# A change to a kernel

A Trainium2 kernel in raw Bass. Each change is traced through the code before it is run; then its result is given, and at the end why.

## The inputs

The reference program's inputs, by name, type and shape:

~~~text
x: float32 [3125, 64]
src: int32 [103125]
dst: int32 [103125]
edge_attr_64: float32 [103125, 64]
edge_attr_9: float32 [103125, 9]
L0_gnn_W_l: float32 [64, 64]
L0_gnn_b_l: float32 [64]
L0_gnn_W_r: float32 [64, 64]
L0_gnn_gamma: float32 [64]
L0_gnn_beta: float32 [64]
L1_gnn_W: float32 [64, 64]
L1_gnn_b: float32 [64]
L2_gnn_Wq: float32 [64, 128]
L2_gnn_Cqk: float32 [64, 9, 128]
L2_gnn_Cv: float32 [64, 9, 128]
L2_gnn_k_w1: float32 [64, 64]
L2_gnn_k_b1: float32 [64]
L2_gnn_k_w2: float32 [64, 128]
L2_gnn_k_b2: float32 [128]
L2_gnn_v_w1: float32 [64, 64]
L2_gnn_v_b1: float32 [64]
L2_gnn_v_w2: float32 [64, 128]
L2_gnn_v_b2: float32 [128]
L2_gnn_W_out: float32 [128, 64]
L2_gnn_W_self: float32 [64, 64]
L2_gnn_gamma: float32 [64]
L2_gnn_beta: float32 [64]
L3_gnn_W_msg: float32 [128, 64]
L3_gnn_b_msg: float32 [64]
L3_gnn_W_upd: float32 [128, 64]
L3_gnn_b_upd: float32 [64]
~~~

## The kernel

This version passes the check below. Parts that the changes do not touch are left out, as marked.

~~~python
from contextlib import ExitStack
import concourse.bass as bass
from concourse import mybir
F32 = mybir.dt.float32
F32R = mybir.dt.float32r
BF16 = mybir.dt.bfloat16
I32 = mybir.dt.int32
ALU = mybir.AluOpType
ACT = mybir.ActivationFunctionType
AX_X = mybir.AxisListType.X
P = 128
D = 64
N = 3125
E = 103125
TG = 4
GE = TG * P
G = 2 * (-(-E // (2 * GE)))
T = G * TG
EP = T * P
NB = 26
NP = NB * P
PADN = 3200
NC = 8
CW = NP // NC
S_SH = 9
KC = 5
H = 8
DH = 16
HD = H * DH
EPS = 1e-5
DST_SCALE = 2.0 ** 113
LOWEST = -1e38
assert PADN + P <= NP and PADN >= N and NC * CW == NP and CW <= 512
class Phase:
    sems = []
    def __init__(self, nc, ctx, name):
        self.nc, self.ctx, self.name = nc, ctx, name
    def sem(self, name):
        handle = self.nc.alloc_semaphore(f"{self.name}_{name}")
        self.sems.append(handle)
        return handle
    def sb(self, name, shape, dt=F32):
        return self.ctx.enter_context(self.nc.sbuf_tensor(f"{self.name}_{name}", shape, dt))
    def ps(self, name, shape):
        return self.ctx.enter_context(self.nc.psum_tensor(f"{self.name}_{name}", shape, F32))
def recycle(nc):
    nc.clear_and_free_semaphores(Phase.sems)
    Phase.sems.clear()
    nc.all_engine_barrier()
def setup(nc, dram, sb):
    with ExitStack() as ctx:
# ... lines 52 to 66 left out
        before = ph.sb("before", [1, 1])
# ... lines 68 to 71 left out
        paths = {name: ph.sb(name, [P, KC, HD]) for name in ("L2_Cqk", "L2_Cv")}
# ... lines 73 to 100 left out
        def _(sp):
            for to, frm in loads:
                sp.dma_start(to, frm).then_inc(loaded, 16)
            sp.wait_ge(scaled_done, 2)
            sp.dma_start(dram["dst_scaled"][1:1 + EP].rearrange("(p t) -> p t", p=P), line_scaled[:]).then_inc(scaled_out, 16)
            sp.dma_start(dram["dst_scaled"][0:1].rearrange("(p t) -> p t", p=1), before[:]).then_inc(scaled_out, 16)
            sp.wait_ge(scaled_out, 32)
# ... lines 108 to 129 left out
        def _(dve):
# ... lines 131 to 135 left out
            for k, name in enumerate(("L2_Cqk", "L2_Cv")):
                dve.tensor_copy(sb[name + "_hi"][:], paths[name][:]).then_inc(split, 1)
                dve.wait_ge(split, k + 1)
                dve.tensor_tensor(sb[name + "_lo"][:], paths[name][:], sb[name + "_hi"][:].bitcast(F32), ALU.subtract)
            dve.tensor_scalar(line_scaled[:], line_cur[:], DST_SCALE, None, ALU.mult).then_inc(scaled_done, 1)
            dve.memset(before[:], -DST_SCALE).then_inc(scaled_done, 1)
            dve.tensor_scalar(tmp_i[:], sb["src_i"][:, 0:T], 7, None, ALU.logical_shift_right).then_inc(step, 1)
# ... lines 143 to 153 left out
            for k in range(2):
                cols = slice(k * half, (k + 1) * half)
                dve.tensor_tensor(sb["dst_local"][:, cols], dst_f[:, cols], base_ps[:, k, 0:half],
                                  ALU.subtract).then_inc(tables_done, 1)
                dve.tensor_scalar(sb["node_of_part"][:, cols], base_ps[:, k, 0:half], sb["iota_col"][:, 0:1],
                                  DST_SCALE, ALU.add, ALU.mult).then_inc(tables_done, 1)
        @block.tensor
        def _(pe):
            pe.wait_ge(step, 2)
            pe.wait_ge(dst_float, 1)
            half = T // 2
            for k in range(2):
                mm = nc.tensor.matmul(base_ps[:, k, 0:half], first_row[:], dst_f[:, k * half:(k + 1) * half],
                                      start=True, stop=True)
            mm.then_inc(base_bcast, 1)
def window_bases(nc, engine, sb, first_tile):
    return nc.values_load_multi_w_load_instructions(
        sb["dst_i"][0:1, bass.ds(first_tile, TG)], engines=[engine], min_val=0, max_val=PADN,
        skip_runtime_bounds_check_because="dst holds node numbers below N, and PADN")[1]
def sum_loop(nc, name, dram_table, sb, acc, counts):
    M = D + 1 if counts else D
    with ExitStack() as ctx:
# ... lines 176 to 197 left out
        @block.scalar
        def _(act):
            def stage(g, n, p, first):
                if not first:
                    act.wait_ge(rows_in[p], 64 * n)
                nc.scalar.copy(idx[p][:], sb["src_i"][:, bass.ds(TG * g, TG)]).then_inc(idx_ready[p], 1)
            for p in range(2):
                stage(p, 0, p, True)
            with act.Fori(1, G // 2) as n:
                for p in range(2):
                    stage(2 * n + p, n, p, False)
# ... lines 209 to 211 left out
            def gather(g, n, p, first):
                pool.wait_ge(idx_ready[p], n + 1)
                if not first:
                    pool.wait_ge(sums_ready, g - 1)
                pool.sem_inc(pool_go, 1)
                for t in range(TG):
                    pool.indirect_dma_start(
                        rows[p][:, t, 0:D], None, dram_table,
                        bass.IndirectOffsetOnAxis(ap=idx[p][:, t:t + 1], axis=0)).then_inc(rows_in[p], 16)
# ... lines 221 to 249 left out
            def add(g, p):
                bases = window_bases(nc, mybir.EngineType.DVE, sb, TG * g)
                for t in range(TG):
                    base = bases[t]
                    if t == 0:
                        dve.wait_ge(sums_ready, g + 1)
                    if not (isinstance(g, int) and g == 0 and t == 0):
                        dve.wait_ge(added, TG * g + t)
                    dve.tensor_tensor(acc[0:M, bass.ds(base, P)], acc[0:M, bass.ds(base, P)], sums[p][0:M, t, :],
                                      ALU.add).then_inc(added, 1)
# ... lines 260 to 301 left out
            def _(sp):
                sp.wait_ge(hist_copied, 1)
                sp.dma_start(dram_deg_of(sb), sb["out_deg"][:]).then_inc(sb["deg_out_sem"], 16)
                sp.wait_ge(sb["deg_out_sem"], 16)
def dram_deg_of(sb):
    return sb["dram_out_deg"].rearrange("(a b) -> a b", a=NB)
def chunks(ps, rows=D):
    return ps[0:rows, :, 0:CW]
def nodes(t, rows=D):
    return t[0:rows, :].rearrange("p (c w) -> p c w", c=NC)
def node_products(nc, ps, terms, rows=D):
    for c in range(NC):
        for k, (w, x) in enumerate(terms):
            mm = nc.tensor.matmul(ps[0:rows, c, 0:CW], w, x[:, c * CW:(c + 1) * CW],
                                  start=(k == 0), stop=(k == len(terms) - 1))
    return mm
def count_reciprocals(nc, sb):
    with ExitStack() as ctx:
# ... lines 320 to 325 left out
        def _(sp):
            sp.dma_start(deg[:], sb["dram_out_deg"].partition_broadcast(D)).then_inc(deg_in, 16)
        @block.tensor
        def _(pe):
            node_products(nc, ps, [(sb["cnt_spread"][:], sb["acc"][0:D + 1, :])]).then_inc(spread, 1)
        @block.vector
        def _(dve):
            dve.wait_ge(spread, 1)
            dve.tensor_scalar(nodes(sb["rec_in"]), chunks(ps), 1.0, None, ALU.max).then_inc(step, 1)
            dve.wait_ge(deg_in, 16)
            dve.tensor_scalar(deg[:], deg[:], 1.0, None, ALU.max).then_inc(step, 1)
            dve.wait_ge(step, 2)
            dve.reciprocal(sb["rec_in"][:], sb["rec_in"][:]).then_inc(rec_done, 1)
            dve.reciprocal(deg[:], deg[:]).then_inc(src_rec, 1)
        @block.scalar
        def _(act):
            act.wait_ge(rec_done, 1)
            nc.scalar.activation(sb["rsqrt_in"][:], sb["rec_in"][:], ACT.Sqrt).then_inc(step, 1)
            act.wait_ge(src_rec, 1)
            nc.scalar.activation(sb["rsqrt_out"][:], deg[:], ACT.Sqrt).then_inc(step, 1)
def node_linear(nc, name, sb, acc, factor, terms, bias, out, relu=False):
    with ExitStack() as ctx:
# ... lines 348 to 353 left out
        def _(dve):
            dve.tensor_tensor(agg[:], acc[0:D, :], factor[:], ALU.mult).then_inc(scaled, 1)
        @block.tensor
        def _(pe):
            pe.wait_ge(scaled, 1)
            node_products(nc, ps, [(w, agg[:] if x is None else x) for w, x in terms]).then_inc(summed, 1)
        @block.scalar
        def _(act):
            act.wait_ge(summed, 1)
            nc.scalar.activation(nodes(out), chunks(ps), ACT.Relu if relu else ACT.Identity,
                                 bias=bias[:, 0:1]).then_inc(done, 1)
def batch_norm(nc, name, sb, h, gamma, beta, relu):
    with ExitStack() as ctx:
# ... lines 367 to 373 left out
        def _(dve):
            dve.tensor_reduce(total, h[:, 0:N], AX_X, ALU.add).then_inc(step, 1)
            dve.wait_ge(step, 1)
            dve.tensor_scalar(mean, total, 1.0 / N, None, ALU.mult).then_inc(step, 1)
            dve.wait_ge(step, 2)
            dve.tensor_scalar(h[:], h[:], mean, None, ALU.subtract).then_inc(step, 1)
            dve.wait_ge(step, 3)
            dve.tensor_tensor(sq[:], h[:, 0:N], h[:, 0:N], ALU.mult).then_inc(step, 1)
            dve.wait_ge(step, 4)
            dve.tensor_reduce(sqsum, sq[:], AX_X, ALU.add).then_inc(step, 1)
            dve.wait_ge(step, 5)
            dve.tensor_scalar(var, sqsum, 1.0 / N, EPS, ALU.mult, ALU.add).then_inc(var_done, 1)
            dve.wait_ge(std_done, 1)
            dve.reciprocal(rstd, std).then_inc(step, 1)
            dve.wait_ge(step, 6)
            dve.tensor_tensor(scale, rstd, gamma[:], ALU.mult).then_inc(affine, 1)
        @block.scalar
        def _(act):
            act.wait_ge(var_done, 1)
            nc.scalar.activation(std, var, ACT.Sqrt).then_inc(std_done, 1)
            act.wait_ge(affine, 1)
            nc.scalar.activation(h[:], h[:], ACT.Relu if relu else ACT.Identity, bias=beta[:, 0:1],
                                 scale=scale).then_inc(std_done, 1)
def add_layer_norm(nc, name, sb, x, h):
    with ExitStack() as ctx:
# ... lines 399 to 405 left out
        def _(dve):
            dve.tensor_tensor(x[:], x[:], h[:], ALU.add).then_inc(sum_done, 1)
            dve.wait_ge(mean_done, 1)
            dve.tensor_tensor(nodes(x), nodes(x), chunks(ps), ALU.subtract).then_inc(step, 1)
            dve.wait_ge(step, 1)
            dve.tensor_tensor(sq[:], x[:], x[:], ALU.mult).then_inc(sq_done, 1)
            dve.wait_ge(var_done, 1)
            dve.tensor_scalar(nodes(sq), chunks(ps), EPS, None, ALU.add).then_inc(step, 1)
            dve.wait_ge(std_done, 1)
            dve.reciprocal(sq[:], sq[:]).then_inc(step, 1)
            dve.wait_ge(step, 3)
            dve.tensor_tensor(x[:], x[:], sq[:], ALU.mult).then_inc(done, 1)
        @block.tensor
        def _(pe):
            pe.wait_ge(sum_done, 1)
            node_products(nc, ps, [(sb["mean_mat"][:], x)]).then_inc(mean_done, 1)
            pe.wait_ge(sq_done, 1)
            node_products(nc, ps, [(sb["mean_mat"][:], sq)]).then_inc(var_done, 1)
        @block.scalar
        def _(act):
            act.wait_ge(step, 2)
            nc.scalar.activation(sq[:], sq[:], ACT.Sqrt).then_inc(std_done, 1)
def write_rows(nc, name, sb, x, terms, width, outs, factor=None, bias=None):
    with ExitStack() as ctx:
# ... lines 430 to 438 left out
        def _(dve):
            if factor is None:
                dve.tensor_copy(xs[:], x[:]).then_inc(scaled, 1)
            else:
                dve.tensor_tensor(xs[:], x[:], factor[:], ALU.mult).then_inc(scaled, 1)
            for r, blocks in enumerate(rounds):
                dve.wait_ge(made, r + 1)
# ... lines 446 to 448 left out
                if bias is None:
                    dve.tensor_copy(dst, src).then_inc(copied, 1)
                else:
                    nc.vector.tensor_copy(dst[:, :, 0:D], src[:, :, 0:D])
                    dve.tensor_tensor(dst[:, :, D:2 * D], src[:, :, D:2 * D],
                                      bias[:].unsqueeze(1).to_broadcast([P, k, D]), ALU.add).then_inc(copied, 1)
        @block.tensor
        def _(pe):
            pe.wait_ge(scaled, 1)
            for r, blocks in enumerate(rounds):
                if r >= 2:
                    pe.wait_ge(copied, r - 1)
                for b in blocks:
                    at = (b - blocks[0]) * width
                    for col, w in terms:
                        o = ps[:, r % 2, at + col:at + col + (D if w is None else w.shape[1])]
                        if w is None:
                            mm = nc.tensor.transpose(o, xs[:, b * P:(b + 1) * P], sb["ident"][0:D, 0:D])
                        else:
                            mm = nc.tensor.matmul(o, xs[:, b * P:(b + 1) * P], w, start=True, stop=True)
                mm.then_inc(made, 1)
        @block.sync
        def _(sp):
            sp.wait_ge(copied, len(rounds))
            n = 0
            for to, col, w in outs:
                full = to.shape[0] // P
                sp.dma_start(to[0:full * P, :].rearrange("(b p) f -> p b f", p=P),
                             rows[:, 0:full, col:col + w]).then_inc(out_sem, 16)
                n += 16
                if to.shape[0] % P:
                    sp.dma_start(to[full * P:, :], rows[0:to.shape[0] % P, full, col:col + w]).then_inc(out_sem, 16)
                    n += 16
            sp.wait_ge(out_sem, n)
def attention_loop(nc, dram, sb):
    with ExitStack() as ctx:
# ... lines 485 to 488 left out
        feat_in = [ph.sem(f"feat_in{p}") for p in two]
        sh_in = [ph.sem(f"sh_in{p}") for p in two]
        dst_in = [ph.sem(f"dst_in{p}") for p in two]
        qwin_in = [ph.sem(f"qwin_in{p}") for p in two]
        xt_ps, hid_ps, q_ps, w_ps, k_ps, v_ps, vt_ps, attn_ps, sum_ps = (
            ph.sem(n) for n in ("xt_ps", "hid_ps", "q_ps", "w_ps", "k_ps", "v_ps", "vt_ps", "attn_ps", "sum_ps"))
        (pick_ready, z_ready, low_ready, ran, topped, shifted, onehot_ready, kw_ready, u_ready, vw_ready,
         dve_set) = (
            ph.sem(n) for n in ("pick_ready", "z_ready", "low_ready", "ran", "topped", "shifted", "onehot_ready",
                                "kw_ready", "u_ready", "vw_ready", "dve_set"))
        xt_sb, hid_sb, w_sb, ex_sb, vt_sb, sum_sb, high_sb = (
            ph.sem(n) for n in ("xt_sb", "hid_sb", "w_sb", "ex_sb", "vt_sb", "sum_sb", "high_sb"))
        masked, vx_ready = ph.sem("masked"), ph.sem("vx_ready")
        added, acc_clear = ph.sem("added"), ph.sem("acc_clear")
        STEPS = 2 + 2 * TG
# ... lines 504 to 506 left out
        feat = [ph.sb(f"feat{p}", [D, GE]) for p in two]
        sh = [ph.sb(f"sh{p}", [P, KC, GE]) for p in two]
        dst = [ph.sb(f"dst{p}", [P, GE + 1]) for p in two]
        qwin = [ph.sb(f"qwin{p}", [P, TG, HD]) for p in two]
        xt = [ph.sb(f"xt{p}", [P, GE]) for p in two]
        z = ph.sb("z", [P, 2, GE])
        z_hi = [ph.sb(f"z_hi{p}", [P, KC, GE], F32R) for p in two]
        z_lo = [ph.sb(f"z_lo{p}", [P, KC - 1, GE], F32R) for p in two]
        hid = [ph.sb(f"hid{p}", [P, GE]) for p in two]
        wk = ph.sb("wk", [P, GE])
# ... lines 517 to 524 left out
        top = ph.sb("top", [P, GE])
        ex = [ph.sb(f"ex{p}", [P, GE + 1]) for p in two]
        zero = ph.sb("zero", [P, 1])
        vt = ph.sb("vt", [P, TG, HD])
        et = ph.sb("et", [P, TG, HD])
        sums = [ph.sb(f"sums{p}", [P, TG, P]) for p in two]
        dens = [ph.sb(f"dens{p}", [P, TG, P]) for p in two]
        b_xt, b_hid_vt, b_q, b_wk_sum, b_wv_den, b_k, b_v, b_attn = (
            ph.ps(n, [P, 512]) for n in ("b_xt", "b_hid_vt", "b_q", "b_wk_sum", "b_wv_den", "b_k", "b_v", "b_attn"))
        block = ctx.enter_context(nc.Block())
        def run_rounds(eng, prepare, body):
            prepare(0, 0, 0)
            body(0, 0, 0, True, True, False)
            body(1, 0, 1, True, True, True)
            body(2, 1, 0, True, True, True)
            body(3, 1, 1, True, True, True)
            with eng.Fori(2, G // 2 - 1) as n:
                for p in two:
                    body(2 * n + p, n, p, True, True, True)
            body(G - 2, G // 2 - 1, 0, True, True, True)
            body(G - 1, G // 2 - 1, 1, False, True, True)
            body(G, G // 2, 0, False, False, True)
        def after(g, n, p):
            return g + 1, n + p, 1 - p
        def is_first(g, k):
            return isinstance(g, int) and g == k
        @block.scalar
        def _(act):
            def stage_idx(g, p):
                nc.scalar.copy(idx[p][:], sb["src_i"][:, bass.ds(TG * g, TG)]).then_inc(idx_ready[p], 1)
            def prepare(g, n, p):
                act.wait_ge(xt_ps, g + 1)
                nc.scalar.copy(xt[p][:], b_xt[:]).then_inc(xt_sb, 1)
                stage_idx(g + 2, p)
                act.wait_ge(hid_ps, g + 1)
                nc.scalar.activation(hid[p][:], b_hid_vt[:], ACT.Relu, bias=sb["L2_b1"][:, 0:1]).then_inc(hid_sb, 1)
                high(g, p, 0)
            def high(g, p, c):
                act.wait_ge(z_ready, KC * g + c + 1)
                nc.scalar.copy(z_hi[p][:, c, :], z[:, c % 2, :]).then_inc(high_sb, 1)
            def body(g, n, p, next, front, back):
                q = 1 - p
                if back:
                    act.wait_ge(shifted, 2 * g)
                    nc.scalar.activation(ex[q][:], ex[q][:], ACT.Exp).then_inc(ex_sb, 1)
                if next:
                    prepare(*after(g, n, p))
                if next:
                    high(g + 1, q, 1)
                if front:
                    act.wait_ge(w_ps, g + 1)
                    if not is_first(g, 0):
                        act.wait_ge(vw_ready, g)
                    nc.scalar.activation(wk[:], b_wk_sum[:], ACT.Identity, bias=sb["L2_k_b2"][:, 0:1]).then_inc(w_sb, 1)
                    nc.scalar.activation(wv[:], b_wv_den[:], ACT.Identity, bias=sb["L2_v_b2"][:, 0:1]).then_inc(w_sb, 1)
                if next:
                    for c in range(2, KC):
                        high(g + 1, q, c)
                if back:
                    act.wait_ge(vt_ps, g)
                    nc.scalar.copy(vt[:], b_hid_vt[:].rearrange("p (t c) -> p t c", t=TG)).then_inc(vt_sb, 1)
                    nc.scalar.copy(et[:], b_wv_den[:].rearrange("p (t c) -> p t c", t=TG)).then_inc(vt_sb, 1)
                    act.wait_ge(sum_ps, g)
                    if not (is_first(g, 1) or is_first(g, 2)):
                        act.wait_ge(added, STEPS * (g - 2))
                    nc.scalar.copy(sums[q][:], b_wk_sum[:].rearrange("p (t c) -> p t c", t=TG)).then_inc(sum_sb, 1)
                    nc.scalar.copy(dens[q][:], b_wv_den[:].rearrange("p (t c) -> p t c", t=TG)).then_inc(sum_sb, 1)
            def first(g, n, p):
                prepare(g, n, p)
                for c in range(1, KC):
                    high(g, p, c)
            stage_idx(0, 0)
            stage_idx(1, 1)
            run_rounds(act, first, body)
        @block.gpsimd
        def _(pool):
            def gather(g, n, p, first):
                pool.wait_ge(idx_ready[p], n + 1)
                if not first:
                    pool.wait_ge(xt_ps, g - 1)
                pool.sem_inc(pool_go, 1)
                for t in range(TG):
                    pool.indirect_dma_start(
                        rows[p][:, t, :], None, dram["x_twice"],
                        bass.IndirectOffsetOnAxis(ap=idx[p][:, t:t + 1], axis=0)).then_inc(rows_in[p], 16)
            def add(g, p):
                bases = window_bases(nc, mybir.EngineType.Pool, sb, TG * g)
                factor = ex[p][:, GE:GE + 1]
                steps = [(sb["acc"], bases[0], 1, factor, ALU.mult), (sb["den"], bases[0], 1, factor, ALU.mult)]
                for t in range(TG):
                    steps.append((sb["acc"], bases[t], P, sums[p][:, t, :], ALU.add))
                    steps.append((sb["den"], bases[t], P, dens[p][:, t, :], ALU.add))
                pool.wait_ge(sum_sb, 2 * (g + 1))
                for k, (acc, base, width, term, op) in enumerate(steps):
                    if k >= 2:
                        pool.wait_ge(added, STEPS * g + k - 1)
                    elif not is_first(g, 0):
                        pool.wait_ge(added, STEPS * g)
                    pool.sem_inc(pool_go, 1)
# ... lines 624 to 627 left out
            def make_mask(g, n, p, first):
                pool.wait_ge(dst_in[p], 16 * (n + 1))
                if not first:
                    pool.wait_ge(topped, g - 1)
                pool.tensor_tensor(mask[p][:, 0:GE], dst[p][:, 0:GE], dst[p][:, 1:GE + 1], ALU.subtract).then_inc(masked, 1)
            def weigh(g, p):
                pool.wait_ge(ex_sb, g + 1)
                pool.wait_ge(vw_ready, g + 1)
                if not is_first(g, 0):
                    pool.wait_ge(vt_ps, g)
                pool.tensor_tensor(vx[:], ex[p][:, 0:GE], vw[p][:], ALU.mult).then_inc(vx_ready, 1)
            for p in two:
                gather(p, 0, p, True)
# ... lines 641 to 665 left out
        def _(sp):
            def load(g, n, p, first):
                edges = bass.ds(g * GE, GE)
                if not first:
                    sp.wait_ge(hid_ps, g - 1)
                sp.dma_start(feat[p][:], dram["edge_feat"][:, edges]).then_inc(feat_in[p], 16)
                bases = window_bases(nc, mybir.EngineType.SP, sb, TG * g)
                if not first:
                    sp.wait_ge(z_ready, KC * (g - 1))
                for k in two:
                    sp.dma_start(sh[p][k * D:(k + 1) * D, :, :], dram["edge_sh"][k::2, edges].partition_broadcast(D)
                                 ).then_inc(sh_in[p], 16)
                if not first:
                    sp.wait_ge(masked, g - 1)
                    sp.wait_ge(pick_ready, g - 1)
                sp.dma_start(dst[p][:], dram["dst_scaled"][bass.ds(g * GE, GE + 1)].partition_broadcast(P)
                             ).then_inc(dst_in[p], 16)
                if not first:
                    sp.wait_ge(q_ps, g - 1)
                for t in range(TG):
                    sp.dma_start(qwin[p][:, t, :], dram["q_rows"][bass.ds(bases[t], P), :]).then_inc(qwin_in[p], 16)
            for p in two:
                load(p, 0, p, True)
            with sp.Fori(1, G // 2) as n:
                for p in two:
                    load(2 * n + p, n, p, False)
        @block.tensor
        def _(pe):
            def prepare(g, n, p):
                pe.wait_ge(rows_in[p], 64 * (n + 1))
                if not is_first(g, 0):
                    pe.wait_ge(xt_sb, g)
                for t in range(TG):
                    mm = nc.tensor.transpose(b_xt[:, t * P:(t + 1) * P], rows[p][:, t, :], sb["ident"][:])
                mm.then_inc(xt_ps, 1)
                if is_first(g, 1) or is_first(g, 2):
                    pe.wait_ge(hid_sb, g)
                pe.wait_ge(feat_in[p], 16 * (n + 1))
                nc.tensor.matmul(b_hid_vt[:], sb["L2_w1"][:], feat[p][:], start=True, stop=True).then_inc(hid_ps, 1)
            def pick_q(g, n, p):
                pe.wait_ge(qwin_in[p], 64 * (n + 1))
                pe.wait_ge(pick_ready, g + 1)
                for t in range(TG):
                    mm = nc.tensor.matmul(b_q[:, t * P:(t + 1) * P], qwin[p][:, t, :], pick[:, t, :],
                                          start=True, stop=True)
                mm.then_inc(q_ps, 1)
            def split_product(bank, name, p):
                hi, lo = sb[name + "_hi"], sb[name + "_lo"]
                for c in range(KC - 1):
                    nc.tensor.matmul(bank[:], hi[:, c, :], z_hi[p][:, c, :], start=(c == 0), stop=False)
                    nc.tensor.matmul(bank[:], lo[:, c, :], z_hi[p][:, c, :], start=False, stop=False)
                    nc.tensor.matmul(bank[:], hi[:, c, :], z_lo[p][:, c, :], start=False, stop=False)
                nc.tensor.matmul(bank[:], hi[:, KC - 1, :], z_hi[p][:, KC - 1, :], start=False, stop=False)
                return nc.tensor.matmul(bank[:], lo[0:D, KC - 1, :], z_hi[p][0:D, KC - 1, :], start=False, stop=True)
            def body(g, n, p, next, front, back):
                q = 1 - p
                if next:
                    prepare(*after(g, n, p))
                if front:
                    pe.wait_ge(hid_sb, g + 1)
                    if back and not is_first(g, 1):
                        pe.wait_ge(sum_sb, 2 * (g - 1))
                        pe.sem_inc(pe_go, 1)
                    nc.tensor.matmul(b_wk_sum[:], sb["L2_w2"][0:D, :], hid[p][0:D, :], start=True, stop=True)
                    nc.tensor.matmul(b_wv_den[:], sb["L2_w2"][D:P, :], hid[p][D:P, :], start=True,
                                     stop=True).then_inc(w_ps, 1)
                    pe.wait_ge(low_ready, KC * (g + 1))
                    split_product(b_k, "L2_Cqk", p).then_inc(k_ps, 1)
                    if back:
                        pe.wait_ge(vw_ready, g)
                    split_product(b_v, "L2_Cv", p).then_inc(v_ps, 1)
                if back:
                    pe.wait_ge(vx_ready, g)
                    if front:
                        pe.wait_ge(w_sb, 2 * (g + 1))
                    if next:
                        pe.wait_ge(hid_sb, g + 2)
                    for t in range(TG):
                        nc.tensor.transpose(b_hid_vt[:, t * P:(t + 1) * P], vx[:, t * P:(t + 1) * P], sb["ident"][:])
                    for t in range(TG):
                        mm = nc.tensor.transpose(b_wv_den[:, t * P:(t + 1) * P], ex[q][:, t * P:(t + 1) * P],
                                                 sb["ident"][:])
                    mm.then_inc(vt_ps, 1)
                if front:
                    pe.wait_ge(u_ready, g + 1)
                    nc.tensor.matmul(b_attn[:], sb["head_sum"][:], u[:], start=True, stop=True).then_inc(attn_ps, 1)
                if next:
                    pick_q(*after(g, n, p))
                if back:
                    pe.wait_ge(vt_sb, 2 * g)
                    pe.wait_ge(onehot_ready, g)
                    for t in range(TG):
                        nc.tensor.matmul(b_wk_sum[:, t * P:(t + 1) * P], vt[:, t, :], onehot[:, t, :],
                                         start=True, stop=True)
                    for t in range(TG):
                        mm = nc.tensor.matmul(b_wv_den[:, t * P:(t + 1) * P], et[:, t, :], onehot[:, t, :],
                                              start=True, stop=True)
                    mm.then_inc(sum_ps, 1)
            def first(g, n, p):
                prepare(g, n, p)
                pick_q(g, n, p)
            run_rounds(pe, first, body)
        @block.vector
        def _(dve):
            dve.memset(run[1][:], LOWEST).then_inc(dve_set, 1)
            dve.memset(mask[0][:, GE:GE + 1], 0.0).then_inc(dve_set, 1)
            dve.memset(mask[1][:, GE:GE + 1], 0.0).then_inc(dve_set, 1)
            dve.memset(zero[:], 0.0).then_inc(dve_set, 1)
            def backward(t, n):
                a = t[:]
                return bass.AP(a.tensor, a.offset + n - 1, [list(a.ap[0]), [-1, GE]])
            def make_pick(g, n, p):
                dve.wait_ge(dst_in[p], 16 * (n + 1))
                dve.tensor_tensor(pick[:], dst[p][:, 1:GE + 1].rearrange("p (t e) -> p t e", t=TG),
                                  sb["node_of_part"][:, bass.ds(TG * g, TG)].unsqueeze(2).to_broadcast([P, TG, P]),
                                  ALU.is_equal).then_inc(pick_ready, 1)
            def split_z(g, n, p):
                dve.wait_ge(sh_in[p], 32 * (n + 1))
                dve.wait_ge(xt_sb, g + 1)
                def low(c):
                    dve.wait_ge(high_sb, KC * g + c + 1)
                    if c < KC - 1:
                        dve.tensor_tensor(z_lo[p][:, c, :], z[:, c % 2, :], z_hi[p][:, c, :].bitcast(F32),
                                          ALU.subtract).then_inc(low_ready, 1)
                    else:
                        dve.tensor_tensor(z_hi[p][D:P, c, :], z[D:P, c % 2, :], z_hi[p][D:P, c, :].bitcast(F32),
                                          ALU.subtract).then_inc(low_ready, 1)
                def make(c):
                    if c >= 2:
                        dve.wait_ge(low_ready, KC * g + c - 1)
                    elif not is_first(g, 0):
                        dve.wait_ge(low_ready, KC * g)
                    dve.tensor_tensor(z[:, c % 2, :], xt[p][:], sh[p][:, c, :], ALU.mult).then_inc(z_ready, 1)
                for stage, c in ((make, 0), (make, 1), (low, 0), (low, 1), (make, 2), (make, 3), (low, 2), (make, 4),
                                 (low, 3), (low, 4)):
                    stage(c)
            def maxima(g, n, p):
                q = 1 - p
                dve.wait_ge(attn_ps, g + 1)
                dve.wait_ge(masked, g + 1)
                dve.tensor_tensor_scan(run[p][:], mask[p][:, 0:GE], b_attn[:], run[q][:, GE - 1:GE],
                                       ALU.add, ALU.max).then_inc(ran, 1)
                dve.wait_ge(ran, g + 1)
                dve.tensor_tensor_scan(backward(top, GE), backward(mask[p], GE + 1), backward(run[p], GE), LOWEST,
                                       ALU.add, ALU.max).then_inc(topped, 1)
                dve.wait_ge(topped, g + 1)
                if not (is_first(g, 0) or is_first(g, 1)):
                    dve.wait_ge(added, STEPS * (g - 1))
                dve.tensor_tensor(ex[p][:, 0:GE], b_attn[:], top[:], ALU.subtract).then_inc(shifted, 1)
                dve.scalar_tensor_tensor(out=ex[p][:, GE:GE + 1], in0=run[q][:, GE - 1:GE], scalar=top[:, 0:1],
                                         in1=zero[:], op0=ALU.subtract, op1=ALU.min).then_inc(shifted, 1)
            def body(g, n, p, next, front, back):
                q = 1 - p
                if back:
                    if not is_first(g, 1):
                        dve.wait_ge(sum_ps, g - 1)
                    dve.tensor_tensor(onehot[:], sb["iota_row"][:].unsqueeze(1).to_broadcast([P, TG, P]),
                                      sb["dst_local"][:, bass.ds(TG * g - TG, TG)].unsqueeze(2).to_broadcast([P, TG, P]),
                                      ALU.is_equal).then_inc(onehot_ready, 1)
                if next:
                    split_z(*after(g, n, p))
                if front:
                    dve.wait_ge(k_ps, g + 1)
                    dve.wait_ge(w_sb, 2 * (g + 1))
                    dve.tensor_tensor(u[:], b_k[:], wk[:], ALU.mult).then_inc(kw_ready, 1)
                    dve.wait_ge(q_ps, g + 1)
                    dve.wait_ge(kw_ready, g + 1)
                    dve.tensor_tensor(u[:], b_q[:], u[:], ALU.mult).then_inc(u_ready, 1)
                if next:
                    make_pick(*after(g, n, p))
                if front:
                    dve.wait_ge(v_ps, g + 1)
                    dve.tensor_tensor(vw[p][:], b_v[:], wv[:], ALU.mult).then_inc(vw_ready, 1)
                    maxima(g, n, p)
            def first(g, n, p):
                make_pick(g, n, p)
                split_z(g, n, p)
            dve.wait_ge(dve_set, 4)
            run_rounds(dve, first, body)
def attention_out(nc, sb, h):
    with ExitStack() as ctx:
        ph = Phase(nc, ctx, "attn_out")
        step, scaled, summed = (ph.sem(n) for n in ("step", "scaled", "summed"))
        ps = ph.ps("ps", [P, NC, 512])
        block = ctx.enter_context(nc.Block())
        @block.vector
        def _(dve):
            dve.tensor_scalar(sb["den"][:], sb["den"][:], 1e-16, None, ALU.add).then_inc(step, 1)
            dve.wait_ge(step, 1)
            dve.reciprocal(sb["den"][:], sb["den"][:]).then_inc(step, 1)
            dve.wait_ge(step, 2)
            dve.tensor_tensor(sb["acc"][:], sb["acc"][:], sb["den"][:], ALU.mult).then_inc(scaled, 1)
            dve.wait_ge(summed, 1)
            dve.tensor_copy(nodes(h), chunks(ps))
        @block.tensor
        def _(pe):
            pe.wait_ge(scaled, 1)
            node_products(nc, ps, [(sb["L2_W_self"][:], sb["x_t"]), (sb["L2_W_out"][:], sb["acc"])]).then_inc(summed, 1)
def message_loop(nc, dram, sb):
    with ExitStack() as ctx:
# ... lines 866 to 885 left out
        @block.scalar
        def _(act):
            def stage(g, p):
                nc.scalar.copy(idx[p][:], sb["src_i"][:, bass.ds(TG * g, TG)]).then_inc(idx_ready[p], 1)
            def relu(g, p, first):
                act.wait_ge(pre_ready, g + 1)
                if not first:
                    act.wait_ge(sums_ready, g - 1)
                nc.scalar.activation(msg[p][:], pre[p][:], ACT.Relu).then_inc(msg_ready, 1)
            for p in two:
                stage(p, p)
            for p in two:
                relu(p, p, True)
                stage(p + 2, p)
            with act.Fori(1, G // 2 - 1) as n:
                for p in two:
                    relu(2 * n + p, p, False)
                    stage(2 * n + p + 2, p)
            for p in two:
                relu(G - 2 + p, p, False)
        @block.gpsimd
        def _(pool):
            def gather(g, n, p, first):
                pool.wait_ge(idx_ready[p], n + 1)
                if not first:
                    pool.wait_ge(pre_ready, g - 1)
                pool.sem_inc(pool_go, 1)
                for t in range(TG):
                    pool.indirect_dma_start(
                        rows[p][:, t, :], None, dram["a_rows"],
                        bass.IndirectOffsetOnAxis(ap=idx[p][:, t:t + 1], axis=0)).then_inc(rows_in[p], 16)
# ... lines 917 to 922 left out
        def _(sp):
            def load(g, p, first):
                if not first:
                    sp.wait_ge(pick_ready, g - 1)
                sp.dma_start(dst[p][:].rearrange("p t e -> p (t e)"),
                             dram["dst_scaled"][bass.ds(g * GE + 1, GE)].partition_broadcast(P)).then_inc(dst_in[p], 16)
                if not first:
                    sp.wait_ge(picked, g - 1)
                bases = window_bases(nc, mybir.EngineType.SP, sb, TG * g)
                for t in range(TG):
                    sp.dma_start(bwin[p][:, t, :], dram["b_rows"][bass.ds(bases[t], P), :]).then_inc(bwin_in[p], 16)
# ... lines 934 to 939 left out
        def _(pe):
            def choose(g, n, p, first):
                pe.wait_ge(bwin_in[p], 64 * (n + 1))
                pe.wait_ge(pick_ready, g + 1)
                if not first:
                    pe.wait_ge(pre_ready, g - 1)
                for t in range(TG):
                    mm = nc.tensor.matmul(at_dst[p][:, t * D:(t + 1) * D], pick[p][:, t, :], bwin[p][:, t, :],
                                          start=True, stop=True)
                mm.then_inc(picked, 1)
            def total(g, p, first):
                pe.wait_ge(msg_ready, g + 1)
                pe.wait_ge(onehot_ready, g + 1)
                if not first:
                    pe.wait_ge(added, TG * (g - 1))
                for t in range(TG):
                    mm = nc.tensor.matmul(sums[p][0:D, t, :], msg[p][:, t, :], onehot[p][:, t, :], start=True, stop=True)
                mm.then_inc(sums_ready, 1)
# ... lines 958 to 969 left out
        def _(dve):
            def build(g, n, p, first):
                dve.wait_ge(dst_in[p], 16 * (n + 1))
                if not first:
                    dve.wait_ge(sums_ready, g - 1)
                dve.tensor_tensor(pick[p][:], dst[p][:],
                                  sb["node_of_part"][:, bass.ds(TG * g, TG)].unsqueeze(2).to_broadcast([P, TG, P]),
                                  ALU.is_equal).then_inc(pick_ready, 1)
                dve.tensor_tensor(onehot[p][:], sb["iota_row"][:].unsqueeze(1).to_broadcast([P, TG, P]),
                                  sb["dst_local"][:, bass.ds(TG * g, TG)].unsqueeze(2).to_broadcast([P, TG, P]),
                                  ALU.is_equal).then_inc(onehot_ready, 1)
            def join(g, n, p, first):
                dve.wait_ge(rows_in[p], 64 * (n + 1))
                dve.wait_ge(picked, g + 1)
                if not first:
                    dve.wait_ge(msg_ready, g - 1)
                dve.tensor_tensor(pre[p][:], rows[p][:], at_dst[p][:, 0:TG * D].rearrange("p (t d) -> p t d", t=TG),
                                  ALU.add).then_inc(pre_ready, 1)
            def add(g, p):
                bases = window_bases(nc, mybir.EngineType.DVE, sb, TG * g)
                for t in range(TG):
                    base = bases[t]
                    if t == 0:
                        dve.wait_ge(sums_ready, g + 1)
                    if not (isinstance(g, int) and g == 0 and t == 0):
                        dve.wait_ge(added, TG * g + t)
                    cols = bass.ds(base, P)
                    dve.tensor_tensor(sb["acc"][0:D, cols], sb["acc"][0:D, cols], sums[p][0:D, t, :],
                                      ALU.add).then_inc(added, 1)
# ... lines 999 to 1015 left out
def program(nc, dram, out):
    Phase.sems.clear()
    with ExitStack() as ctx:
        sb = {}
        def table(name, shape, dt=F32):
            sb[name] = ctx.enter_context(nc.sbuf_tensor(name, shape, dt))
# ... lines 1022 to 1042 left out
        for name in ("L2_Cqk_hi", "L2_Cqk_lo", "L2_Cv_hi", "L2_Cv_lo"):
            table(name, [P, KC, HD], F32R)
        table("L3_W_msg", [D, 2 * D])
        table("L3_b_msg", [P, D])
# ... lines 1047 to 1051 left out
        sb["deg_out_sem"] = ctx.enter_context(nc.semaphore("deg_out"))
        def scratch(name, shape):
            dram[name] = nc.dram_tensor(name, shape, F32, kind="Internal").ap()
# ... lines 1055 to 1062 left out
        with ExitStack() as early:
            for name in ("src_hi", "src_lo"):
                sb[name] = early.enter_context(nc.sbuf_tensor(name, [P, T], F32))
            setup(nc, dram, sb)
            for name in ("h", "rsqrt_in", "rsqrt_out"):
                sb[name] = early.enter_context(nc.sbuf_tensor(name, [D, NP], F32))
# ... lines 1069 to 1082 left out
        sb["h"] = ctx.enter_context(nc.sbuf_tensor("h_late", [D, NP], F32))
# ... lines 1084 to 1093 left out
def kernel(**inputs):
# ... lines 1095 to 1119 left out
    dram = {k: nc.dram_tensor("in_" + k, v.shape, mybir.dt.from_np(v.dtype), kind="ExternalInput").ap()
            for k, v in arrays.items()}
    out = nc.dram_tensor("out", (N, D), F32, kind="ExternalOutput").ap()
# ... lines 1123 to 1126 left out
~~~

## The check

Each version is built for the chip and then run in the instruction-level simulator with its race detector on. The run must end, and the outputs must be finite and agree with the reference within bounds. A version can fail by a data race, a semaphore race, a deadlock, NaN or inf, wrong values, a read of memory that it has not written, or a refusal by the build. The simulator fills memory that was never written with NaN and refuses most reads of bytes that still belong to an earlier tile.

## Change 1, to the kernel above

~~~diff
--- before.py
+++ after.py
@@ -558,32 +558,32 @@
                 stage_idx(g + 2, p)
                 act.wait_ge(hid_ps, g + 1)
                 nc.scalar.activation(hid[p][:], b_hid_vt[:], ACT.Relu, bias=sb["L2_b1"][:, 0:1]).then_inc(hid_sb, 1)
-                high(g, p, 0)
+                for c in range(3):
+                    high(g, p, c)
             def high(g, p, c):
                 act.wait_ge(z_ready, KC * g + c + 1)
                 nc.scalar.copy(z_hi[p][:, c, :], z[:, c % 2, :]).then_inc(high_sb, 1)
             def body(g, n, p, next, front, back):
                 q = 1 - p
-                if back:
-                    act.wait_ge(shifted, 2 * g)
-                    nc.scalar.activation(ex[q][:], ex[q][:], ACT.Exp).then_inc(ex_sb, 1)
-                if next:
-                    prepare(*after(g, n, p))
-                if next:
-                    high(g + 1, q, 1)
                 if front:
+                    high(g, p, 4)
                     act.wait_ge(w_ps, g + 1)
                     if not is_first(g, 0):
                         act.wait_ge(vw_ready, g)
                     nc.scalar.activation(wk[:], b_wk_sum[:], ACT.Identity, bias=sb["L2_k_b2"][:, 0:1]).then_inc(w_sb, 1)
                     nc.scalar.activation(wv[:], b_wv_den[:], ACT.Identity, bias=sb["L2_v_b2"][:, 0:1]).then_inc(w_sb, 1)
                 if next:
-                    for c in range(2, KC):
-                        high(g + 1, q, c)
+                    prepare(*after(g, n, p))
                 if back:
                     act.wait_ge(vt_ps, g)
                     nc.scalar.copy(vt[:], b_hid_vt[:].rearrange("p (t c) -> p t c", t=TG)).then_inc(vt_sb, 1)
                     nc.scalar.copy(et[:], b_wv_den[:].rearrange("p (t c) -> p t c", t=TG)).then_inc(vt_sb, 1)
+                if next:
+                    high(g + 1, q, 3)
+                if front:
+                    act.wait_ge(shifted, 2 * g + 2)
+                    nc.scalar.activation(ex[p][:], ex[p][:], ACT.Exp).then_inc(ex_sb, 1)
+                if back:
                     act.wait_ge(sum_ps, g)
                     if not (is_first(g, 1) or is_first(g, 2)):
                         act.wait_ge(added, STEPS * (g - 2))
@@ -591,8 +591,7 @@
                     nc.scalar.copy(dens[q][:], b_wv_den[:].rearrange("p (t c) -> p t c", t=TG)).then_inc(sum_sb, 1)
             def first(g, n, p):
                 prepare(g, n, p)
-                for c in range(1, KC):
-                    high(g, p, c)
+                high(g, p, 3)
             stage_idx(0, 0)
             stage_idx(1, 1)
             run_rounds(act, first, body)
@@ -698,8 +697,6 @@
                 for t in range(TG):
                     mm = nc.tensor.transpose(b_xt[:, t * P:(t + 1) * P], rows[p][:, t, :], sb["ident"][:])
                 mm.then_inc(xt_ps, 1)
-                if is_first(g, 1) or is_first(g, 2):
-                    pe.wait_ge(hid_sb, g)
                 pe.wait_ge(feat_in[p], 16 * (n + 1))
                 nc.tensor.matmul(b_hid_vt[:], sb["L2_w1"][:], feat[p][:], start=True, stop=True).then_inc(hid_ps, 1)
             def pick_q(g, n, p):
@@ -709,35 +706,43 @@
                     mm = nc.tensor.matmul(b_q[:, t * P:(t + 1) * P], qwin[p][:, t, :], pick[:, t, :],
                                           start=True, stop=True)
                 mm.then_inc(q_ps, 1)
-            def split_product(bank, name, p):
+            def split_product(bank, name, g, p, waits):
                 hi, lo = sb[name + "_hi"], sb[name + "_lo"]
                 for c in range(KC - 1):
+                    if waits:
+                        pe.wait_ge(low_ready, KC * g + c + 1)
                     nc.tensor.matmul(bank[:], hi[:, c, :], z_hi[p][:, c, :], start=(c == 0), stop=False)
                     nc.tensor.matmul(bank[:], lo[:, c, :], z_hi[p][:, c, :], start=False, stop=False)
                     nc.tensor.matmul(bank[:], hi[:, c, :], z_lo[p][:, c, :], start=False, stop=False)
+                if waits:
+                    pe.wait_ge(low_ready, KC * (g + 1))
                 nc.tensor.matmul(bank[:], hi[:, KC - 1, :], z_hi[p][:, KC - 1, :], start=False, stop=False)
                 return nc.tensor.matmul(bank[:], lo[0:D, KC - 1, :], z_hi[p][0:D, KC - 1, :], start=False, stop=True)
             def body(g, n, p, next, front, back):
                 q = 1 - p
-                if next:
-                    prepare(*after(g, n, p))
                 if front:
+                    split_product(b_k, "L2_Cqk", g, p, True).then_inc(k_ps, 1)
                     pe.wait_ge(hid_sb, g + 1)
-                    if back and not is_first(g, 1):
+                    if is_first(g, 1):
+                        pe.wait_ge(w_sb, 2)
+                    elif back:
                         pe.wait_ge(sum_sb, 2 * (g - 1))
                         pe.sem_inc(pe_go, 1)
                     nc.tensor.matmul(b_wk_sum[:], sb["L2_w2"][0:D, :], hid[p][0:D, :], start=True, stop=True)
                     nc.tensor.matmul(b_wv_den[:], sb["L2_w2"][D:P, :], hid[p][D:P, :], start=True,
                                      stop=True).then_inc(w_ps, 1)
-                    pe.wait_ge(low_ready, KC * (g + 1))
-                    split_product(b_k, "L2_Cqk", p).then_inc(k_ps, 1)
+                if next:
+                    prepare(*after(g, n, p))
+                if front:
                     if back:
                         pe.wait_ge(vw_ready, g)
-                    split_product(b_v, "L2_Cv", p).then_inc(v_ps, 1)
+                    split_product(b_v, "L2_Cv", g, p, False).then_inc(v_ps, 1)
                 if back:
                     pe.wait_ge(vx_ready, g)
                     if front:
                         pe.wait_ge(w_sb, 2 * (g + 1))
+                    else:
+                        pe.wait_ge(sum_sb, 2 * (g - 1))
                     if next:
                         pe.wait_ge(hid_sb, g + 2)
                     for t in range(TG):
@@ -776,29 +781,41 @@
                 return bass.AP(a.tensor, a.offset + n - 1, [list(a.ap[0]), [-1, GE]])
             def make_pick(g, n, p):
                 dve.wait_ge(dst_in[p], 16 * (n + 1))
+                if not is_first(g, 0):
+                    dve.wait_ge(q_ps, g)
                 dve.tensor_tensor(pick[:], dst[p][:, 1:GE + 1].rearrange("p (t e) -> p t e", t=TG),
                                   sb["node_of_part"][:, bass.ds(TG * g, TG)].unsqueeze(2).to_broadcast([P, TG, P]),
                                   ALU.is_equal).then_inc(pick_ready, 1)
-            def split_z(g, n, p):
-                dve.wait_ge(sh_in[p], 32 * (n + 1))
-                dve.wait_ge(xt_sb, g + 1)
-                def low(c):
-                    dve.wait_ge(high_sb, KC * g + c + 1)
-                    if c < KC - 1:
-                        dve.tensor_tensor(z_lo[p][:, c, :], z[:, c % 2, :], z_hi[p][:, c, :].bitcast(F32),
-                                          ALU.subtract).then_inc(low_ready, 1)
-                    else:
-                        dve.tensor_tensor(z_hi[p][D:P, c, :], z[D:P, c % 2, :], z_hi[p][D:P, c, :].bitcast(F32),
-                                          ALU.subtract).then_inc(low_ready, 1)
-                def make(c):
-                    if c >= 2:
-                        dve.wait_ge(low_ready, KC * g + c - 1)
-                    elif not is_first(g, 0):
-                        dve.wait_ge(low_ready, KC * g)
-                    dve.tensor_tensor(z[:, c % 2, :], xt[p][:], sh[p][:, c, :], ALU.mult).then_inc(z_ready, 1)
-                for stage, c in ((make, 0), (make, 1), (low, 0), (low, 1), (make, 2), (make, 3), (low, 2), (make, 4),
-                                 (low, 3), (low, 4)):
-                    stage(c)
+            def make(g, n, p, c):
+                if c == 0:
+                    dve.wait_ge(sh_in[p], 32 * (n + 1))
+                    dve.wait_ge(xt_sb, g + 1)
+                if c >= 2:
+                    dve.wait_ge(low_ready, KC * g + c - 1)
+                elif not is_first(g, 0):
+                    dve.wait_ge(low_ready, KC * g)
+                dve.tensor_tensor(z[:, c % 2, :], xt[p][:], sh[p][:, c, :], ALU.mult).then_inc(z_ready, 1)
+            def low(g, n, p, c):
+                dve.wait_ge(high_sb, KC * g + c + 1)
+                if c < KC - 1:
+                    dve.tensor_tensor(z_lo[p][:, c, :], z[:, c % 2, :], z_hi[p][:, c, :].bitcast(F32),
+                                      ALU.subtract).then_inc(low_ready, 1)
+                else:
+                    dve.tensor_tensor(z_hi[p][D:P, c, :], z[D:P, c % 2, :], z_hi[p][D:P, c, :].bitcast(F32),
+                                      ALU.subtract).then_inc(low_ready, 1)
+            def split_begin(*group):
+                make(*group, 0)
+                make(*group, 1)
+                low(*group, 0)
+                low(*group, 1)
+                make(*group, 2)
+            def split_go_on(*group):
+                make(*group, 3)
+                low(*group, 2)
+            def split_end(*group):
+                make(*group, 4)
+                low(*group, 3)
+                low(*group, 4)
             def maxima(g, n, p):
                 q = 1 - p
                 dve.wait_ge(attn_ps, g + 1)
@@ -815,31 +832,37 @@
                 dve.scalar_tensor_tensor(out=ex[p][:, GE:GE + 1], in0=run[q][:, GE - 1:GE], scalar=top[:, 0:1],
                                          in1=zero[:], op0=ALU.subtract, op1=ALU.min).then_inc(shifted, 1)
             def body(g, n, p, next, front, back):
-                q = 1 - p
+                if front:
+                    split_end(g, n, p)
+                if next:
+                    make_pick(*after(g, n, p))
                 if back:
                     if not is_first(g, 1):
                         dve.wait_ge(sum_ps, g - 1)
                     dve.tensor_tensor(onehot[:], sb["iota_row"][:].unsqueeze(1).to_broadcast([P, TG, P]),
                                       sb["dst_local"][:, bass.ds(TG * g - TG, TG)].unsqueeze(2).to_broadcast([P, TG, P]),
                                       ALU.is_equal).then_inc(onehot_ready, 1)
-                if next:
-                    split_z(*after(g, n, p))
                 if front:
                     dve.wait_ge(k_ps, g + 1)
-                    dve.wait_ge(w_sb, 2 * (g + 1))
+                    dve.wait_ge(w_sb, 2 * g + 1)
                     dve.tensor_tensor(u[:], b_k[:], wk[:], ALU.mult).then_inc(kw_ready, 1)
                     dve.wait_ge(q_ps, g + 1)
                     dve.wait_ge(kw_ready, g + 1)
                     dve.tensor_tensor(u[:], b_q[:], u[:], ALU.mult).then_inc(u_ready, 1)
                 if next:
-                    make_pick(*after(g, n, p))
+                    split_begin(*after(g, n, p))
                 if front:
                     dve.wait_ge(v_ps, g + 1)
+                    dve.wait_ge(w_sb, 2 * g + 2)
                     dve.tensor_tensor(vw[p][:], b_v[:], wv[:], ALU.mult).then_inc(vw_ready, 1)
+                if next:
+                    split_go_on(*after(g, n, p))
+                if front:
                     maxima(g, n, p)
             def first(g, n, p):
                 make_pick(g, n, p)
-                split_z(g, n, p)
+                split_begin(g, n, p)
+                split_go_on(g, n, p)
             dve.wait_ge(dve_set, 4)
             run_rounds(dve, first, body)
 def attention_out(nc, sb, h):
~~~

### Trace

1. Hunks in order.
 - ACT `prepare` issues highs 0 to 2. ACT `body` runs high 4, wk/wv, `prepare(g+1)`, vt/et, high 3, exp of `ex[p]` (was `ex[q]`, a round later), sums/dens. ACT `first` adds high 3.
 - PE `prepare` loses a `hid_sb` wait.
 - `split_product` gets per-chunk `low_ready` waits for b_k. PE `body` puts b_k before the w matmuls and `prepare(g+1)` after them. There is a new `w_sb` wait at g=1 and a `sum_sb` wait at g=G.
 - DVE `make_pick` gains a `q_ps` wait. `split_z` becomes begin, go_on and end. `make_pick(g+1)` now precedes `u`, and the `w_sb` waits are split.

2. Counts of z. The DVE order is make 0, 1, low 0, 1, make 2 | make 3, low 2 | make 4, low 3, 4. Makes and lows each rise in c, so `z_ready` 5g+c+1 and `low_ready` 5g+c+1 name chunk c. ACT highs run 0,1,2 / 3 / 4, also rising. For g=0: make 2 waits `low_ready` 1, make 3 waits 2, make 4 waits 3, and all are issued earlier on DVE. For g=1, makes 0 and 1 wait `low_ready` 5, reached by `split_end(0)` at the top of body(0). Each low follows its high, so a slot of `z` is rewritten only after both readers. Closed.

3. Can b_k read a chunk early? PE waits 5g+c+1 before chunk c, and low c waited on high c, so `z_hi` and `z_lo` are there. Low 4 writes only `z_hi[p][D:P, 4]`, read after `low_ready` 5(g+1). b_v has no waits but follows b_k on PE. Rewriting `z_hi` two groups later: ACT highs of g+1 follow `act.wait_ge(vw_ready, g)`, which means b_v of g-1 was finished. High 4 of g+1 is later still. `z_lo` of g+1 follows DVE's `v_ps` g wait in body(g-1). Holds.

4. Does b_k of g+1 overwrite a bank `u` still reads? PE waited `u_ready` g+1 in body(g) before attention; the b_k read precedes that. b_v is covered by `vw_ready` g. The order is explicit.

5. `make_pick(g+1)` now comes before `u(g)`, so `pick_ready` no longer shows that b_q was read. Can `pick_q(g+1)` overwrite b_q? In PE `body`, `pe.wait_ge(u_ready, g + 1)` stands before `pick_q(*after(...))`, and the `u_ready` instruction is the reader of b_q. The single `pick` buffer: `dve.wait_ge(q_ps, g)` with g+1 passed needs `pick_q(g)`, issued in body(g-1) or in `first`. For g=0, `make_pick(1)` waits `q_ps` 1, given by PE `first`, which needs only `pick_ready` 1 from DVE. No cycle.

6. Removed `hid_sb` wait. `prepare(1)` runs in body(0) after `hid_sb` 1; `prepare(2)` in body(1) after `hid_sb` 2. From `prepare(3)` on, b_hid_vt holds vt of the preceding round, and PE waited `vt_sb` for that round before its sums. The vt transposes wait `hid_sb` g+2, so hid of g+1 has been read. At g=G-1 and G no new hid is written.

7. Banks b_wk_sum and b_wv_den. Body(1): `w_sb` 2 shows that wk/wv of group 0 were read. Body(2): `sum_sb` 2, sums of group 0 copied in ACT body(1); PE also waited `w_sb` 4 in body(1). A middle body(10) waits 18. The ex transposes wait `w_sb` 2(g+1), and the sums matmuls wait `vt_sb` 2g. Body(G): exp now precedes the dens copy on ACT, so `vx_ready` no longer implies it; the new `sum_sb` 2(G-1) wait covers that.

8. `ex[p]` now gets Exp in its own round. `shifted` 2g+2 counts both writes of `maxima(g)`. `maxima` waits `added` STEPS*(g-1), so Pool's add of g-2 has read the factor; that add needed `sum_sb` 2(g-1), hence `sum_ps` g-1, hence the transposes of that buffer. `vt`/`et` are rewritten after ACT's `sum_ps` g-1 of the preceding body. `ex_sb` still counts one per group, so `weigh` meets g+1.

9. `xt[q]` in ACT `prepare(g+1)`: its last reader is make 4 of g-1, and high 4 of g-1 waited for that make. `hid[q]`: the `w_ps` g wait in the preceding body. `wk`: `vw_ready` g follows both `u` steps on DVE. DVE reads `wk` after `w_sb` 2g+1 and `wv` after 2g+2, in ACT's issue order. `vw[p]` of g is written after `v_ps` g+1, and PE waited `vx_ready` g-1 the round before, so `weigh(g-2)` is done. `onehot` keeps its `sum_ps` wait.

10. Deadlock by a middle round. PE: b_k needs DVE `split_end(g)`, which needs ACT high 4 and high 3, both at or before the top. Then w needs `hid_sb` g+1 and `sum_sb` 2(g-1), the end of ACT body(g-1). ACT wk/wv, then `prepare(g+1)` after PE's prepare. DVE: `u` needs k, wk, q; `split_begin(g+1)` needs ACT's xt and highs 0, 1, none behind vt. ACT vt needs `vx_ready` g from exp of g-1, given in body(g-1). PE vt needs `hid_sb` g+2, before the highs. High 3 needs make 3, and DVE's go_on needs only `v_ps`, `wv` and high 2. `maxima` needs attention, which PE issues after vt. Exp follows. Sums need `sum_ps` g: `vt_sb` 2g and `onehot_ready` g are earlier. No cycle among these three.

11. Pool and its loop order (lines 641 to 665) are left out. A new edge touches it: `sum_sb` of round g now follows exp, hence `masked` g+1. If Pool ran add(g-1) before mask g there would be a cycle; `make_mask` has two mask buffers and besides `dst_in` waits only `topped` g-1, which allows two ahead. No printed line shows a cycle. SP's load(g+1) needs `hid_ps` g, `z_ready` 5g, `pick_ready` g and `q_ps` g, all reached before PE body(g) needs it, and `masked` g from Pool.

12. Ends. Body(0): `back` false, no sum waits. Body(G-1): `next` false, split_end(G-1) runs, no new makes, exp of G-1 runs. Body(G): ACT takes vt and sums only; PE needs `vx_ready` G, reachable. Operands are unchanged in kind; `q` is unused in the new DVE body.

13. Forecast: a pass. The riskiest new access is `pick_q(g+1)` into b_q after the early `make_pick`; `pe.wait_ge(u_ready, g + 1)` closes it. The remaining doubt is the unseen Pool order.

Verdict before the run: it passes the check (chance of passing: 82 in 100).

### Result

The version passed the check.

## Why change 1 passed

A near version failed with a data race:

~~~text
PsumBankConflict: PSUM bank conflict (core 0): PE WRITE(attn_b_wv_den) and the earlier Activation READ(attn_b_wv_den) both use PSUM bank 4, partitions 0-31, and nothing orders them: the earlier instruction is Activation instruction #3440 and engine PE is only synchronized with Activation instructions through #3438.
Prior Instruction I-1870 : ACT TensorCopy out=[dt.float32@attn_dens0_set:[[512, 128], [1, 512]]] in=[dt.float32@attn_b_wv_den_set:[[512, 128], [1, 512]]]  update:S[attn_sum_sb]++1
[cut]
~~~

From that version to this one:

~~~diff
--- before.py
+++ after.py
@@ -742,4 +742,6 @@
                     if front:
                         pe.wait_ge(w_sb, 2 * (g + 1))
+                    else:
+                        pe.wait_ge(sum_sb, 2 * (g - 1))
                     if next:
                         pe.wait_ge(hid_sb, g + 2)
~~~

The place that could most easily have broken is `b_wv_den` in the last round, `body(G, G // 2, 0, False, False, True)`, with G = 202. PE there transposes `ex[q]` into `b_wv_den`, the bank that ACT's `dens` copy of round G-1 reads.

In the passing kernel above, `exp` of group G-1 stood in ACT `body(G)`, behind the `dens` copy of round G-1. `pe.wait_ge(vx_ready, g)` therefore covered that copy, through `ex_sb` and Pool's `weigh`. The change moves the exponential into round G-1, before `sums` and `dens`, so `vx_ready` G no longer implies the copy. Rounds 2 to G-1 still wait `sum_sb` 2(g-1) before the w matmuls; round G has no such matmuls.

The new `else: pe.wait_ge(sum_sb, 2 * (g - 1))` waits for 402, which is 2 copies in each of rounds 1 to 201, the `dens` copy of round 201 among them.

The near version lacks exactly those two lines. Its message names PE WRITE and Activation READ of `attn_b_wv_den`, bank 4, with the read into `attn_dens0_set`: `dens[0]` in round 201, where p = 1 and q = 0. PE knew ACT only through #3438, and the copy is #3440. The rule comes from the Trainium skill's PSUM page and the message: two engines on one bank and quadrant need an order.

On a chip. No chip run of this version is shown, and a pass in the simulator leaves that open.

The trace in hindsight. The forecast was right. Step 7 decided it: "exp now precedes the dens copy on ACT, so `vx_ready` no longer implies it", closed by the `sum_sb` 2(G-1) wait, which is 402 at G = 202. Step 13 ranked `b_q` as riskiest; the near run failed on `b_wv_den`, which step 7 had already closed.



Step 11 rested on the left-out Pool order; the pass shows that this order does not deadlock in the simulator.

To carry over. When an instruction moves ahead of a PSUM copy on its own engine, check each wait that covered that copy only through the instruction's later place. Include the final round, where the waits of the skipped `front` part are absent.
